# Splitting the stores and reloads of the dense count blocks into four column pieces, with a stored-semaphore per staging buffer and a progress semaphore raised once per piece

A Trainium2 kernel in raw Bass, reviewed for correctness before it was run.

## The reference

~~~python
import numpy as np
import jax
import jax.numpy as jnp
def _softmax(x, axis=-1):
    return jax.nn.softmax(x, axis=axis)
def _gelu(x):
    return jax.nn.gelu(x, approximate=True)
def _silu(x):
    return jax.nn.silu(x)
def _sigmoid(x):
    return jax.nn.sigmoid(x)
def _layernorm(x, axis=-1, eps=1e-05):
    m = jnp.mean(x, axis=axis, keepdims=True)
    v = jnp.var(x, axis=axis, keepdims=True)
    return (x - m) / jnp.sqrt(v + eps)
def _scatter_add(tgt, idx, src, axis=0):
    return tgt.at[idx].add(src)
def _segment_sum(src, seg, n):
    return jax.ops.segment_sum(src, seg, n)
kernel_name = 'mk_gnn_resnorm_d1_gnn_r16_9d0d69'
def setup_inputs(seed: int=0):
    np.random.seed(seed)
    _w = jnp.asarray
    def _rec_inputs():
        import jax
        import jax.numpy as jnp
        _gk = jax.random.key(seed)
        x = -0.0003713 + 1 * jax.random.normal(jax.random.fold_in(_gk, 1), (6250, 256), jnp.float32)
        src = jax.random.randint(jax.random.fold_in(_gk, 2), (100000,), 0, 6250, jnp.int32)
        dst = jax.random.randint(jax.random.fold_in(_gk, 3), (100000,), 0, 6250, jnp.int32)
        _o = jnp.argsort(dst, stable=True)
        src = src[_o]
        dst = dst[_o]
        return (x, src, dst)
    x, src, dst = _rec_inputs()
    def _L0_gnn_setup():
        import jax, jax.numpy as jnp
        import numpy as np
        N_NODES = 3125
        def _gcn_layer(h_in, W, b, src, dst, norm_edge, n_nodes):
            h = h_in @ W
            msg = h[src] * norm_edge[:, None]
            agg = jax.ops.segment_sum(msg, dst, num_segments=n_nodes)
            return agg + b
        key = jax.random.key(seed)
        ks = jax.random.split(key, 8)
        n, c_in, c_out = (N_NODES, 256, 256)
        hid = 2 * c_out
        E = 50000
        x = jax.random.normal(ks[0], (n, c_in), dtype=jnp.float32)
        edge_index = jax.random.randint(ks[1], (2, E), 0, n, dtype=jnp.int64)
        def glorot(k, fan_in, fan_out):
            s = jnp.sqrt(6.0 / (fan_in + fan_out)).astype(jnp.float32)
            return jax.random.uniform(k, (fan_in, fan_out), jnp.float32, -s, s)
        return {'x': x, 'edge_index': edge_index, 'W1': glorot(ks[2], c_in, hid), 'b1': jnp.zeros((hid,), jnp.float32), 'W2': glorot(ks[3], hid, hid), 'b2': jnp.zeros((hid,), jnp.float32), 'W3': glorot(ks[4], hid, c_out), 'b3': jnp.zeros((c_out,), jnp.float32)}
    _L0_gnn_all = _L0_gnn_setup()
    _L0_gnn_in = {k: v for k, v in _L0_gnn_all.items() if k in ('W1', 'b1', 'W2', 'b2', 'W3', 'b3')}
    del _L0_gnn_all
    return {'x': x, 'src': src, 'dst': dst, 'L0_gnn_W1': _L0_gnn_in['W1'], 'L0_gnn_b1': _L0_gnn_in['b1'], 'L0_gnn_W2': _L0_gnn_in['W2'], 'L0_gnn_b2': _L0_gnn_in['b2'], 'L0_gnn_W3': _L0_gnn_in['W3'], 'L0_gnn_b3': _L0_gnn_in['b3']}
def reference(x, src, dst, L0_gnn_W1, L0_gnn_b1, L0_gnn_W2, L0_gnn_b2, L0_gnn_W3, L0_gnn_b3):
    import jax
    import jax.numpy as jnp
    def _L0_gnn_ref(x, edge_index, W1, b1, W2, b2, W3, b3):
        import jax, jax.numpy as jnp
        import numpy as np
        N_NODES = 3125
        def _gcn_layer(h_in, W, b, src, dst, norm_edge, n_nodes):
            h = h_in @ W
            msg = h[src] * norm_edge[:, None]
            agg = jax.ops.segment_sum(msg, dst, num_segments=n_nodes)
            return agg + b
        n = x.shape[0]
        loops = jnp.arange(n, dtype=edge_index.dtype)
        src = jnp.concatenate([edge_index[0], loops])
        dst = jnp.concatenate([edge_index[1], loops])
        deg = jax.ops.segment_sum(jnp.ones_like(dst, dtype=x.dtype), dst, num_segments=n)
        dinv = jnp.where(deg > 0, jax.lax.rsqrt(deg), 0.0)
        norm_edge = dinv[src] * dinv[dst]
        h = x
        for W, b in ((W1, b1), (W2, b2), (W3, b3)):
            h = jax.nn.relu(_gcn_layer(h, W, b, src, dst, norm_edge, n))
        return h
    edge_index = jnp.stack([src, dst])
    x = _layernorm(x + _L0_gnn_ref(x, edge_index, L0_gnn_W1, L0_gnn_b1, L0_gnn_W2, L0_gnn_b2, L0_gnn_W3, L0_gnn_b3), axis=-1)
    return x
_drawn_inputs = setup_inputs
def setup_inputs(seed=0):
    import zlib
    import numpy as np
    out = dict(_drawn_inputs(seed))
    spreads = {'L0_gnn_b1': (0.0, 0.267), 'L0_gnn_b2': (0.0, 0.1), 'L0_gnn_b3': (0.0, 0.1)}
    factors = {'L0_gnn_W1': 8.0}
    for name, (base, spread) in spreads.items():
        noise = np.random.default_rng([zlib.crc32(name.encode()), seed]).standard_normal(out[name].shape)
        drawn = base * np.exp(spread * noise) if base else spread * noise
        out[name] = jnp.asarray(drawn.astype(out[name].dtype))
    for name, factor in factors.items():
        out[name] = (out[name] * factor).astype(out[name].dtype)
    return out
~~~

## The kernel before

This version passed the check below.

Parts that the change does not touch are left out, as marked.

~~~python
from contextlib import ExitStack
import concourse.bass as bass
from concourse import mybir
from concourse.alu_op_type import AluOpType as ALU
F32 = mybir.dt.float32
BF16 = mybir.dt.bfloat16
I32 = mybir.dt.int32
ACT = mybir.ActivationFunctionType
AX = mybir.AxisListType
P = 128
SLOTS = 18
FRONT = 9
GROUPS = [range(0, 1), range(1, 3), range(3, 6), range(6, 9), range(9, 12), range(12, 15), range(15, 18)]
SURE = 16
ORDER = [*range(0, SURE - 1), *range(SURE, SLOTS), SURE - 1]
HOT_DVE = 32
HOT_ACT = 4
HALF = 64
SIDE = 4
HOT = HOT_DVE + HOT_ACT
LAST_PLACES = [(1, 2, 4), (3, 5, 5), (5, 9, 12)]
BIG = 1 << 20
DENSE = 24
QUAD = 4
PARTS = 3
NONE = 255
PAIRS = 8
LN_EPS = 1e-5
def gnn_program(nc, x, src, dst, W1, b1, W2, b2, W3, b3, out):
    N, C = x.shape
    E = src.shape[0]
    HID = W1.shape[1]
    T = -(-N // P)
    LAST = N - (T - 1) * P
    CH = -(-E // P)
    RA = -(-CH // P)
    COLS = RA * P
    WHOLE = E // P
    REST = E - WHOLE * P
    SWEEP = -(-CH // SLOTS)
    HALVES = 2 * T
    LATE = (T - 1) * P
    KC, KH = C // P, HID // P
    WIDTH = [C, HID, C]
    HSTEPS = -(-CH // (2 * HOT))
    XG = 7
    XSTEPS = T // XG
    GATHER = T - DENSE
    CHUNKS = DENSE * P // (P * QUAD)
    SPAN = P * QUAD // HALF
    PER_HALF = HALF // QUAD
    QUADS = T * QUAD
    BUILT_FROM = 5
    OVER = 2 * DENSE - (T - BUILT_FROM)
    SHIFTS = [64, 32, 16, 8, 4, 2, 1]
    X_BY = [(0, 1), (0, 2), (1, 1), (0, 3), (1, 2), (0, 4), (1, 3)]
    assert len(X_BY) == XSTEPS
    assert SWEEP * SLOTS <= COLS and CH + SLOTS <= COLS and 2 * HSTEPS * HOT <= COLS
    assert XG * XSTEPS == T and 1 < REST and 0 < LAST < P
    assert CHUNKS * SPAN == 2 * DENSE and T < HALF and (QUAD - 1) * HALF + T <= NONE and DENSE % 2 == 0
    assert COLS > CH + 1 and 2 * PAIRS == PER_HALF and 2 * CHUNKS == 3 * PAIRS // 2 and OVER == 4 and (T - BUILT_FROM) % 4 == 0 and GATHER == DENSE + 1
    ctx = ExitStack()
    with ctx:
        def sb(name, shape, dt=F32):
            return ctx.enter_context(nc.sbuf_tensor(name, shape, dt))
        def sem(name):
            return ctx.enter_context(nc.semaphore(name))
        table = [nc.dram_tensor(f"table{i}", (T * P, w), F32).ap() for i, w in enumerate(WIDTH)]
        places = nc.dram_tensor("places", (SLOTS, P), I32).ap()
        keys = nc.dram_tensor("keys", (COLS, P), I32).ap()
        built = nc.dram_tensor("built", (DENSE * P, T * P), BF16).ap()
# ... lines 72 to 91 left out
        HOT_WORDS = (HALF + HALVES) * HOT_DVE // 2
# ... lines 93 to 96 left out
        hot_l = works[:, at_l:at_l + PER_HALF * P // 2].bitcast(BF16).rearrange("p (b j) -> p b j", j=P)
        blocks = [works[:, 0:T * P // 2].bitcast(BF16).rearrange("p (h d) -> p h d", d=P),
                  rows_flat[:, SLOTS * C:SLOTS * C + T * P // 2].bitcast(BF16).rearrange("p (h d) -> p h d", d=P)]
        mask_words = sel[0:HALF, :, :].rearrange("p a b -> p (a b)")[:, 2 * P:2 * P + 2 * SPAN * P]
# ... lines 101 to 184 left out
        ps_acc = ctx.enter_context(nc.psum_tensor("ps_acc", [P, HID], F32))
        ps_T = ctx.enter_context(nc.psum_tensor("ps_T", [P, HID], F32))
        ps_h = ctx.enter_context(nc.psum_tensor("ps_h", [P, 512], F32))
        ps_o = ctx.enter_context(nc.psum_tensor("ps_o", [P, HID], F32))
        ps_e = [ctx.enter_context(nc.psum_tensor(f"ps_e{i}", [P, 512], F32)) for i in range(2)]
        ps_d = ctx.enter_context(nc.psum_tensor("ps_d", [P, 512], F32))
        ps_l = ctx.enter_context(nc.psum_tensor("ps_l", [P, 512], F32))
# ... lines 192 to 246 left out
        back_ready = sem("back_ready")
        landed = [sem(f"landed{g}") for g in range(len(GROUPS))]
        opened = sem("opened")
        front_used = sem("front_used")
# ... lines 251 to 271 left out
        chunk_sums = sem("chunk_sums")
        firsts_done = sem("firsts_done")
        keys_made = sem("keys_made")
        keys_out = sem("keys_out")
        key_rows_done = sem("key_rows_done")
        kw_in = sem("kw_in")
        key_ready = sem("key_ready")
        key_turned = sem("key_turned")
        key_kept = sem("key_kept")
        hots_ready = sem("hots_ready")
        pair_built = sem("pair_built")
        pair_kept = sem("pair_kept")
        tile_stored = sem("tile_stored")
        split_step = sem("split_step")
        o_split = sem("o_split")
        part_ready = sem("part_ready")
        blocks_in = [sem(f"blocks_in{b}") for b in range(2)]
        dense_done = sem("dense_done")
        dense_taken = sem("dense_taken")
        own_d_in = sem("own_d_in")
        res_d_in = sem("res_d_in")
        acc_d_used = sem("acc_d_used")
        y_d_ready = sem("y_d_ready")
        y3_d_free = sem("y3_d_free")
        y_d_stored = sem("y_d_stored")
        block = ctx.enter_context(nc.Block())
        def nth(phase, t):
            return phase * T + t
        def nth_window(phase, t, per, w):
            return (phase * T + t) * per + w
# ... lines 302 to 306 left out
        def _(sp):
            def edge_loads(to, of, shift, edges_in):
                cut = [(RA - 1) * P * P + shift, WHOLE * P + shift]
                q = WHOLE - (RA - 1) * P
                sp.dma_start(to[:, 0:RA - 1, :],
                             of[shift:cut[0]].rearrange("(a q p) -> q a p", q=P, p=P)).then_inc(edges_in, 16)
                sp.dma_start(to[0:q, RA - 1, :],
                             of[cut[0]:cut[1]].rearrange("(q p) -> q p", p=P)).then_inc(edges_in, 16)
                sp.dma_start(to[q:q + 1, RA - 1, 0:REST - shift],
                             of[cut[1]:E].rearrange("(q p) -> q p", q=1)).then_inc(edges_in, 16)
            sp.sem_inc(made_free, 1)
            sp.sem_inc(y3_free, 1)
            sp.sem_inc(y3_d_free, 1)
            sp.sem_inc(tile_stored, 32)
            sp.wait_ge(cleared, 1)
            edge_loads(raw_dst, dst, 0, dst_in)
            sp.wait_ge(cleared, 2)
            edge_loads(raw_src, src, 0, src_in)
            sp.wait_ge(cleared, 3)
            edge_loads(raw_next, dst, 1, next_in)
            sp.wait_ge(cleared, 4)
            for g in range(XSTEPS):
                lo_t, hi_t = g * XG, (g + 1) * XG
                n = hi_t - lo_t - (g == XSTEPS - 1)
                sp.dma_start(xs[:, lo_t:lo_t + n, :],
                             x[lo_t * P:(lo_t + n) * P, :].rearrange("(t p) c -> p t c", p=P)).then_inc(x_in, 16)
# ... lines 333 to 344 left out
            def phases(per):
                for phase in range(3):
                    width = WIDTH[phase]
                    if phase == 0:
                        sp.wait_ge(table0_out, 16 * XSTEPS)
                    else:
                        sp.wait_ge(stored, 16 * T * phase)
                    def own_rows(t):
                        sp.wait_ge(acc_used, nth(phase, t) + 1)
                        sp.dma_start(acc[:, 0:width], table[phase][bass.ds(t * P, P), :]).then_inc(own_in, 16)
                    def store(t):
                        sp.wait_ge(made_ready, nth(phase, t) + 1)
                        w = WIDTH[phase + 1]
                        sp.dma_start(table[phase + 1][bass.ds(t * P, P), :], made[:, 0:w]).then_inc(stored, 16)
                        sp.wait_ge(stored, 16 * nth(phase, t) + 16)
                        sp.sem_inc(made_free, 1)
                    def store_built(j, of):
                        sp.wait_ge(pair_kept, 2 * PAIRS * (j + 1) + 2)
                        sp.dma_start(built[bass.ds(j * P, P), :], making[of].rearrange("p h d -> p (h d)")).then_inc(tile_stored, 16)
                    def residual(t, n, before):
                        if before is not None:
                            sp.wait_ge(y_step, 2 * before + 1)
                        sp.dma_start(res[0:n, :], x[bass.ds(t * P, n), :]).then_inc(res_in, 16)
                    def result(t, n):
                        sp.wait_ge(y_ready, t + 1)
                        sp.dma_start(out[bass.ds(t * P, n), :], y3[0:n, :]).then_inc(y_stored, 16)
                        sp.wait_ge(y_stored, 16 * t + 16)
                        sp.sem_inc(y3_free, 1)
                    def dense_rows(j, n, first=False):
                        if not first:
                            sp.wait_ge(acc_d_used, j)
                        sp.dma_start(acc_d, table[2][bass.ds((GATHER + j) * P, P), :]).then_inc(own_d_in, 16)
                        if not first:
                            sp.wait_ge(y_step, 2 * of_dense(j - 1) + 1)
                        sp.dma_start(res_d[0:n, :], x[bass.ds((GATHER + j) * P, n), :]).then_inc(res_d_in, 16)
                    def dense_result(j, n):
                        sp.wait_ge(y_d_ready, j + 1)
                        sp.dma_start(out[bass.ds((GATHER + j) * P, n), :], y3_d[0:n, :]).then_inc(y_d_stored, 16)
                        sp.wait_ge(y_d_stored, 16 * j + 16)
                        sp.sem_inc(y3_d_free, 1)
                    def rows_and_store(t):
                        own_rows(t)
                        store(t - 1)
                    own_rows(0)
                    if phase < 2 and per > 1:
                        with sp.Fori(1, T) as t:
                            rows_and_store(t)
                        store(T - 1)
                    elif phase == 0:
                        with sp.Fori(1, BUILT_FROM) as t:
                            rows_and_store(t)
                        with sp.Fori(0, (T - BUILT_FROM) // 4) as i:
                            for b in range(4):
                                rows_and_store(BUILT_FROM + 4 * i + b)
                                if b % 2 == 1:
                                    store_built(2 * i + b // 2, b // 2)
                        store(T - 1)
                    elif phase == 1:
                        for b in range(OVER):
                            rows_and_store(1 + b)
                            if b % 2 == 1:
                                store_built(DENSE - OVER // 2 + b // 2, b // 2)
                        with sp.Fori(OVER + 1, T) as t:
                            rows_and_store(t)
                        store(T - 1)
                    elif per > 1:
                        residual(0, P, None)
                        with sp.Fori(1, T - 1) as t:
                            own_rows(t)
                            residual(t, P, t - 1)
                            result(t - 1, P)
                        own_rows(T - 1)
                        residual(T - 1, LAST, T - 2)
                        result(T - 2, P)
                        result(T - 1, LAST)
                    else:
# ... lines 421 to 432 left out
                        residual(GATHER - 1, P, of_gather(GATHER - 2))
                        dense_rows(DENSE - 1, LAST)
                        result(GATHER - 2, P)
                        dense_result(DENSE - 2, P)
                        result(GATHER - 1, P)
                        dense_result(DENSE - 1, LAST)
                sp.wait_ge(stored, 16 * 2 * T)
                if per > 1:
                    sp.wait_ge(y_stored, 16 * T)
                else:
                    sp.wait_ge(y_stored, 16 * GATHER)
                    sp.wait_ge(y_d_stored, 16 * DENSE)
            sp.wait_ge(control_done, 1)
            general = sp.value_load(general_i[0:1, 0:1], min_val=0, max_val=1)
# ... lines 447 to 451 left out
        def _(pool):
# ... lines 453 to 477 left out
            def window(phase, v, need, nodes=T * P):
                pool.wait_ge(front_idx, v + 1)
                pool.sem_inc(pool_step, 1)
                if need is None:
                    gather(phase, 0, nodes)
# ... lines 483 to 535 left out
        def _(v_):
# ... lines 537 to 571 left out
            with v_.Fori(0, HSTEPS) as i:
                for b in range(2):
                    v_.wait_ge(hot_used, 2 * i + b + 1)
                    c0 = (2 * i + b) * HOT
                    def aside(of, wide):
                        return of[:, bass.ds(c0, HOT_DVE)].rearrange("p (k c) -> p k c", c=SIDE).unsqueeze(2).broadcast_to(
                            [P, HOT_DVE // SIDE, wide, SIDE])
# ... lines 579 to 624 left out
            ins.then_inc(key_rows_done, 1)
            def prepare(n, t, base, part):
                if part == 0:
                    v_.wait_ge(front_used, n + 1)
                elif not isinstance(n, int) or n > 0:
                    v_.wait_ge(opened, n + 1)
                k = part * FRONT
                v.tensor_copy(idx[:, k:k + FRONT], srcT[:, bass.ds(base + k, FRONT)]).then_inc((front_idx, back_idx)[part], 1)
                v.scalar_tensor_tensor(sel[:, k:k + FRONT, :],
                                       numbers.unsqueeze(1).broadcast_to([P, FRONT, P]),
                                       firsts[:, bass.ds(t, 1)],
                                       dstT[:, bass.ds(base + k, FRONT)].unsqueeze(2).broadcast_to([P, FRONT, P]),
                                       ALU.add, ALU.is_equal).then_inc((front_ready, back_ready)[part], 1)
            v.tensor_scalar(tile_i[:, :], srcT[:, 0:SLOTS], P.bit_length() - 1, None, ALU.arith_shift_right)
            step(v.memset(src_dinv[:, :], 0.0))
# ... lines 640 to 649 left out
            for g, group in enumerate(GROUPS):
                if group[0] < FRONT:
                    v_.wait_ge(landed[g], 16 * len(group))
            v.tensor_tensor(rows[:, 0:FRONT, 0:C], rows[:, 0:FRONT, 0:C],
                            src_dinv[:, 0:FRONT].unsqueeze(2).broadcast_to([P, FRONT, C]), ALU.mult).then_inc(front_scaled, 1)
# ... lines 655 to 677 left out
            def early_and_late():
# ... lines 679 to 686 left out
                step(v.tensor_scalar(early_dst[:, :], above[:, 1, :], 1, None, ALU.subtract))
            def prepare_early(n, part):
                if part == 0:
                    v_.wait_ge(front_used, n + 1)
                else:
                    v_.wait_ge(window_done, n)
                k = part * FRONT
                v.tensor_copy(idx[:, k:k + FRONT], early_src[:, k:k + FRONT]).then_inc((front_idx, back_idx)[part], 1)
                v.tensor_tensor(sel[:, k:k + FRONT, :], numbers.unsqueeze(1).broadcast_to([P, FRONT, P]),
                                early_dst[:, k:k + FRONT].unsqueeze(2).broadcast_to([P, FRONT, P]),
                                ALU.is_equal).then_inc((front_ready, back_ready)[part], 1)
            def take_sum(phase, n, tile, first):
                v_.wait_ge(window_done, n + 1)
                if first:
                    v_.wait_ge(own_in, 16 * (tile + 1))
                w = WIDTH[phase]
                v.tensor_tensor(acc[:, 0:w], ps_acc[:, 0:w], acc[:, 0:w], ALU.add).then_inc(sum_taken, 1)
            def normalize(acc_, t, used, used_to, res_, res_in_, n, seq, y3_, y3_free_, ready):
                v.scalar_tensor_tensor(y1[:, :], acc_, dinv[:, bass.ds(t, 1)], b3b[:, :], ALU.mult, ALU.add).then_inc(used, 1)
                v_.wait_ge(used, used_to)
                v_.wait_ge(res_in_, 16 * (n + 1))
# ... lines 708 to 710 left out
                v_.wait_ge(y_step, 2 * seq + 2)
                v_.sem_inc(dve_step, 1)
                v.bn_aggr(mv[:, :], stats[:, :]).then_inc(var_ready, 1)
                v_.wait_ge(sd_ready, seq + 1)
                v.reciprocal(rstd[:, :], sd[:, :]).then_inc(var_ready, 1)
                v_.wait_ge(var_ready, 2 * seq + 2)
                v_.wait_ge(y3_free_, n + 1)
                v.tensor_scalar(y3_, y2[:, :], mv[:, 0:1], rstd[:, 0:1], ALU.subtract, ALU.mult).then_inc(ready, 1)
            def finish(t, taken, seq):
                v_.wait_ge(sum_taken, taken)
                normalize(acc[:, 0:C], t, acc_used, nth(2, t) + 2, res[:, :], res_in, t, seq, y3[:, :], y3_free, y_ready)
            def take_dense(j, into):
                v_.wait_ge(dense_done, j + 1)
                v_.wait_ge(own_d_in, 16 * (j + 1))
                v.tensor_tensor(acc_d, ps_dense[into], acc_d, ALU.add).then_inc(dense_taken, 1)
            def finish_dense(j, seq):
                v_.wait_ge(dense_taken, j + 3)
                normalize(acc_d, GATHER + j, acc_d_used, j + 1, res_d, res_d_in, j, seq, y3_d, y3_d_free, y_d_ready)
            def split(t):
                v_.wait_ge(made_ready, nth(1, t) + 1)
                top, mid, low = (parts[:, bass.ds(t, 1), i, :].rearrange("p a c -> p (a c)") for i in range(PARTS))
                v.tensor_scalar(top, ps_o[:, 0:C], dinv[:, bass.ds(t, 1)], None, ALU.mult).then_inc(split_step, 1)
                v_.wait_ge(split_step, 2 * t + 1)
                v.scalar_tensor_tensor(ps_split, ps_o[:, 0:C], dinv[:, bass.ds(t, 1)], top,
                                       ALU.mult, ALU.subtract).then_inc(o_split, 1)
                v_.wait_ge(o_split, t + 2)
# ... lines 737 to 753 left out
            def one_hots(i):
                v_.wait_ge(pair_built, PAIRS * i + 1)
                at = bass.ds(i * PER_HALF, PER_HALF)
                v.tensor_tensor(hot_j, j_numbers.unsqueeze(1).broadcast_to([P, PER_HALF, QUADS]),
                                lo[:, at].unsqueeze(2).broadcast_to([P, PER_HALF, QUADS]), ALU.is_equal)
                v.tensor_tensor(hot_l, numbers.unsqueeze(1).broadcast_to([P, PER_HALF, P]),
                                hi[:, at].unsqueeze(2).broadcast_to([P, PER_HALF, P]), ALU.is_equal).then_inc(hots_ready, 1)
            def base_of(t):
                return v_.value_load(base_i[0:1, bass.ds(t, 1)], min_val=0, max_val=CH - 1)
            def one_window():
                def steady(phase, t, hots=None):
# ... lines 765 to 784 left out
                steady(0, 4)
                v_.wait_ge(key_kept, len(key_banks))
                with v_.Fori(BUILT_FROM, T) as t:
                    steady(0, t, t - BUILT_FROM)
                to_next(0)
                steady(1, 1, T - BUILT_FROM)
                with v_.Fori(2, OVER + 1) as t:
                    steady(1, t, T - BUILT_FROM - 1 + t)
                    split(t - 2)
                with v_.Fori(OVER + 1, T) as t:
                    steady(1, t)
                    split(t - 2)
# ... lines 797 to 800 left out
                finish(0, nth(2, 0) + 2, 0)
                def pair(t, into):
                    steady(2, t)
                    take_dense(t - 2, into)
# ... lines 805 to 815 left out
            def sweeps():
                def tile_sweep(phase, t, prepared=False):
                    tile = nth(phase, t)
                    def one(w, first, prepared=False):
                        n = nth_window(phase, t, SWEEP, w)
                        if not prepared:
# ... lines 822 to 840 left out
        def _(act):
# ... lines 842 to 857 left out
            with act.Fori(0, HSTEPS) as i:
                for b in range(2):
# ... lines 860 to 862 left out
                    for c in range(HOT_ACT):
                        nc.scalar.activation(away[:, b, c, 0:HALF], steps_f[:, 0:HALF], ACT.Abs, bias=lo[:, bass.ds(c0 + c, 1)], scale=-1.0)
                        last = nc.scalar.activation(away[:, b, c, HALF:], steps_f[:, 0:HALVES], ACT.Abs,
                                                    bias=hi[:, bass.ds(c0 + c, 1)], scale=-1.0)
                    last.then_inc(away_done, 1)
                    act.wait_ge(away_done, 2 * i + b + 1)
# ... lines 869 to 883 left out
            for k in range(FRONT, SLOTS):
                for g, group in enumerate(GROUPS):
                    if k == group[0]:
                        act.wait_ge(landed[g], 16 * len(group))
                ins = nc.scalar.activation(rows[:, k, 0:C], rows[:, k, 0:C], ACT.Copy, scale=src_dinv[:, k:k + 1])
            ins.then_inc(back_scaled, 1)
            act.sem_inc(acc_used, 1)
            act.sem_inc(pair_kept, 2)
            act.wait_ge(weights_in, 16 * 6)
            def scale(phase, t, per):
                n = nth(phase, t)
                w = WIDTH[phase]
                act.wait_ge(sum_taken, (n + 1) * per + 1)
                act.sem_inc(act_step, 1)
                nc.scalar.activation(agg[:, 0:w], acc[:, 0:w], ACT.Copy, scale=dinv[:, bass.ds(t, 1)]).then_inc(agg_ready, 1)
                act.wait_ge(agg_ready, n + 1)
                act.sem_inc(acc_used, 1)
            def relu_T(ps, bias, m):
                nc.scalar.activation(hT[:, m * P:(m + 1) * P], ps, ACT.Relu,
                                     bias=bias[:, m:m + 1]).then_inc(hT_ready, 1)
            def tile(phase, t, per, built_half=None, at_end=False):
                n = nth(phase, t)
                scale(phase, t, per)
                def keep(*gs):
                    if built_half is not None:
                        keep_pairs(*built_half, range(*gs))
                if not at_end:
                    keep(0, PAIRS // 2)
# ... lines 912 to 926 left out
                act.wait_ge(made_free, n + 1)
                act.sem_inc(act_step, 1)
                nc.scalar.activation(made[:, 0:w], ps_o[:, 0:w], ACT.Copy, scale=dinv[:, bass.ds(t, 1)]).then_inc(made_ready, 1)
                if at_end:
                    keep(0, PAIRS)
            def keep_keys():
                for i, bank in enumerate(key_banks):
                    act.wait_ge(key_turned, i + 1)
                    for c in range(PAIRS // 2):
                        to, at = divmod(i * PAIRS // 2 + c, CHUNKS)
                        ins = nc.scalar.activation((lo, hi)[to][:, at * P:(at + 1) * P], bank[:, c * P:(c + 1) * P], ACT.Copy)
                    ins.then_inc(key_kept, 1)
            def keep_pairs(i, j, of, part, gs):
                for g in gs:
                    act.wait_ge(pair_built, PAIRS * i + g + 2)
                    if g == 0 and part == 0:
                        act.wait_ge(tile_stored, 16 * (j + 1))
                        act.sem_inc(act_step, 1)
                    at = part * HALF + 2 * QUAD * g
                    nc.scalar.activation(making[of][:, :, at:at + 2 * QUAD].rearrange("p h (b d) -> p h b d", b=2),
                                         built_banks[g % 2][:, 0:2 * QUADS].rearrange("p (b h d) -> p h b d", b=2, d=QUAD),
                                         ACT.Copy).then_inc(pair_kept, 1)
            def load_blocks(j, into):
                act.dma_start(blocks[into].rearrange("p h d -> p (h d)"), built[bass.ds(j * P, P), :]).then_inc(blocks_in[into], 16)
            def deviation(t):
                act.wait_ge(var_ready, 2 * t + 1)
                nc.scalar.activation(sd[:, :], mv[:, 1:2], ACT.Sqrt, bias=eps[:, 0:1]).then_inc(sd_ready, 1)
            def one_window():
                with act.Fori(0, 3) as t:
                    tile(0, t, 1)
                keep_keys()
                tile(0, 3, 1)
                def four(i, first, phase):
                    for b in range(4):
                        tile(phase, first + b, 1, (4 * i + b, 2 * i + b // 2, b // 2, b % 2),
                             isinstance(i, int) and phase == 0 and b == 3)
                FOURS = (T - BUILT_FROM) // 4
                with act.Fori(0, FOURS - 1) as i:
                    four(i, BUILT_FROM - 1 + 4 * i, 0)
                four(FOURS - 1, T - 5, 0)
                tile(0, T - 1, 1)
                four(FOURS, 0, 1)
                with act.Fori(OVER, T) as t:
                    tile(1, t, 1)
                act.wait_ge(tile_stored, 16 * (DENSE + 2))
                load_blocks(0, 0)
                load_blocks(1, 1)
                deviation(0)
                def two(j, more):
                    for into in range(2):
                        if more:
                            act.wait_ge(dense_done, j + into + 1)
                            load_blocks(j + into + 2, into)
                        deviation(of_gather(j + into + 1))
                        deviation(of_dense(j + into))
                with act.Fori(0, DENSE // 2 - 1) as i:
                    two(2 * i, True)
                two(DENSE - 2, False)
            def sweeps():
                for phase in range(2):
                    with act.Fori(0, T) as t:
                        tile(phase, t, SWEEP)
                with act.Fori(0, T) as t:
                    deviation(t)
            act.wait_ge(control_done, 1)
# ... lines 992 to 997 left out
        def _(pe):
            mm = nc.tensor.matmul
            pe.sem_inc(hot_used, 2)
            pe.sem_inc(front_used, 1)
            pe.sem_inc(sum_taken, 1)
            pe.sem_inc(pair_built, 1)
            pe.sem_inc(o_split, 1)
            pe.sem_inc(dense_taken, 2)
            pe.wait_ge(ident_done, 1)
            def turn_edges(of, floated, turned_, kept, blocks):
                pe.wait_ge(floated, 1)
                for a in blocks:
                    if a >= 2:
                        pe.wait_ge(kept, a - 1)
                    nc.tensor.transpose(ps_e[a % 2][:, 0:P], of[:, a * P:(a + 1) * P], ident[:, :]).then_inc(turned_, 1)
            turn_edges(dst_f, dst_float, edge_turned, edge_kept, range(RA))
            pe.wait_ge(edge_kept, RA)
# ... lines 1015 to 1017 left out
            with pe.Fori(0, HSTEPS) as i:
                for b in range(2):
                    n = 2 * i + b + 1
                    def add(place, tile):
                        return mm(ps_d[0:HALF, 0:HALVES], place, tile, start=False, stop=False, skip_group_check=True)
                    pe.wait_ge(hot_made_v, n)
                    for c in range(HOT_DVE):
# ... lines 1025 to 1054 left out
            mm(ps_T[:, 0:T + 3], ones[:, :], counts[:, :], start=True, stop=True).then_inc(counts_done, 1)
            def slots(phase, n, ks, first, need=None, beside=None):
                w = WIDTH[phase]
                for k in ks:
                    if beside is not None:
                        beside(k)
                    for g, s in enumerate(GROUPS):
                        if k == next(o for o in ORDER if o in s):
                            pe.wait_ge(landed[g], 16 * len(s) * (n + 1))
                    if k == 0:
                        pe.wait_ge(front_ready, n + 1)
# ... lines 1066 to 1068 left out
                    if need is not None and k >= SURE:
                        with pe.If(need >= k):
                            mm(ps_acc[:, 0:w], sel[:, k, :], rows_of[phase][:, k, 0:w], start=False, stop=False)
                        continue
                    ins = mm(ps_acc[:, 0:w], sel[:, k, :], first if k == 0 else rows_of[phase][:, k, 0:w],
                             start=(k == 0), stop=(k == ORDER[-1]))
                    if k == 0:
# ... lines 1076 to 1078 left out
                    if k == ORDER[-1]:
                        ins.then_inc(window_done, 1)
            def turn(phase, t):
                n = nth(phase, t)
                pe.wait_ge(agg_ready, n + 1)
# ... lines 1084 to 1105 left out
            def turn_keys():
                pe.wait_ge(key_ready, 1)
                for i in range(2 * CHUNKS):
                    bank, at = divmod(i, PAIRS // 2)
                    of, c = divmod(i, CHUNKS)
                    if at == 0 and bank == 2:
                        pe.wait_ge(key_kept, 1)
                    ins = nc.tensor.transpose(key_banks[bank][:, at * P:(at + 1) * P],
                                              key_f[:, c, :] if of == 0 else kw_f[:, c, P:2 * P], ident[:, :])
                    if at == PAIRS // 2 - 1:
                        ins.then_inc(key_turned, 1)
            def build(i, g):
                if g == 0:
                    pe.wait_ge(hots_ready, i + 1)
                pe.wait_ge(pair_kept, PAIRS * i + g + 1)
                for b in range(2):
                    ins = mm(built_banks[g % 2][:, b * QUADS:(b + 1) * QUADS], hot_l[:, 2 * g + b, :], hot_j[:, 2 * g + b, :],
                             start=True, stop=True)
                ins.then_inc(pair_built, 1)
            def dense(i, into, hs):
                j = 2 * i + into
                for h in hs:
                    if h == 0:
                        pe.wait_ge(blocks_in[into], 16 * (i + 1))
                        pe.wait_ge(dense_taken, j + 1)
                    counts_of = blocks[into][:, h, :]
                    for i in range(PARTS):
                        ins = mm(ps_dense[into], counts_of, parts[:, h, i, :], start=(h == 0 and i == 0),
                                 stop=(h == T - 1 and i == PARTS - 1))
                    if h == T - 1:
                        ins.then_inc(dense_done, 1)
            def one_window():
                def steady(phase, t, places, beside=None):
                    n = nth(phase, t)
                    need = pe.value_load(need_i[0:1, bass.ds(t, 1)], min_val=0, max_val=99)
                    at = pe.value_load(slot0_i[0:1, bass.ds(t, 1)], min_val=0, max_val=SLOTS - 1)
                    first = rows_of[phase][:, bass.ds(at, 1), 0:WIDTH[phase]].rearrange("p a w -> p (a w)")
                    at_turn, at_hidden, at_product = places
                    slots(phase, n, ORDER[0:at_turn], first, None, beside)
                    if phase < 2:
                        turn(phase, t - 1)
                    slots(phase, n, ORDER[at_turn:at_hidden], None, need, beside)
                    if phase == 0:
# ... lines 1149 to 1153 left out
                def building(i, start=1):
# ... lines 1155 to 1158 left out
                    return beside
                def with_dense(i, into):
                    def beside(k):
                        at = ORDER.index(k)
                        dense(i, into, range(at * T // SLOTS, (at + 1) * T // SLOTS))
                    return beside
                def first_window(phase):
# ... lines 1166 to 1170 left out
                PLACES = [(5, 9, 12), (5, 9, SLOTS)]
# ... lines 1172 to 1179 left out
                steady(0, 4, PLACES[0])
                with pe.Fori(BUILT_FROM, T - 1) as t:
                    steady(0, t, PLACES[0], building(t - BUILT_FROM))
                steady(0, T - 1, LAST_PLACES[0], building(T - 1 - BUILT_FROM, LAST_PLACES[0][2] + 1))
                turn(0, T - 1)
                hidden(T - 1)
                product(0, T - 1)
                first_window(1)
                with pe.Fori(1, OVER + 1) as t:
                    steady(1, t, PLACES[1], building(T - BUILT_FROM - 1 + t))
                with pe.Fori(OVER + 1, T - 1) as t:
                    steady(1, t, PLACES[1])
                steady(1, T - 1, LAST_PLACES[1])
                turn(1, T - 1)
                product(1, T - 1, True)
                first_window(2)
                pe.wait_ge(part_ready, T)
                with pe.Fori(0, DENSE // 2) as i:
                    for into in range(2):
                        steady(2, 2 * i + into + 1, LAST_PLACES[2], with_dense(i, into))
            def sweeps():
                def rest(phase, t, w0):
                    with pe.Fori(w0, SWEEP) as w:
                        slots(phase, nth_window(phase, t, SWEEP, w), ORDER, rows_of[phase][:, 0, 0:WIDTH[phase]])
                    if phase < 2:
                        turn(phase, t)
                        if phase == 0:
                            hidden(t)
# ... lines 1208 to 1222 left out
_INS = ['x', 'src', 'dst', 'L0_gnn_W1', 'L0_gnn_b1', 'L0_gnn_W2', 'L0_gnn_b2', 'L0_gnn_W3', 'L0_gnn_b3']
def kernel(**inputs):
# ... lines 1225 to 1230 left out
    for name in _INS:
        a = _np.ascontiguousarray(inputs[name])
        arrays[f"in_{name}_dram"] = a
        args.append(nc.dram_tensor(f"in_{name}_dram", a.shape, _mybir.dt.from_np(a.dtype), kind="ExternalInput").ap())
    out = nc.dram_tensor("out_0_dram", inputs["x"].shape, _mybir.dt.float32, kind="ExternalOutput").ap()
# ... lines 1236 to 1239 left out
~~~

## The change

Each dense block is 49 sub-blocks wide and used to move between SBUF and DRAM in one large transfer. The change cuts it into the four `PIECES`, so that built tiles are stored as small DMAs spread over two window trips on the sync queue. In the last phase, each piece of a block buffer is refilled as soon as TensorE has finished with that piece. `tile_stored` becomes one semaphore per staging buffer, and `dense_done` becomes `dense_piece`, which rises four times per block.

~~~diff
--- before.py
+++ after.py
@@ -24,8 +24,9 @@
 QUAD = 4
 PARTS = 3
 NONE = 255
 PAIRS = 8
+PIECES = [(0, 13), (13, 25), (25, 37), (37, 49)]
 LN_EPS = 1e-5
 def gnn_program(nc, x, src, dst, W1, b1, W2, b2, W3, b3, out):
     N, C = x.shape
     E = src.shape[0]
@@ -280,14 +281,14 @@
         key_kept = sem("key_kept")
         hots_ready = sem("hots_ready")
         pair_built = sem("pair_built")
         pair_kept = sem("pair_kept")
-        tile_stored = sem("tile_stored")
+        tile_stored = [sem(f"tile_stored{b}") for b in range(2)]
         split_step = sem("split_step")
         o_split = sem("o_split")
         part_ready = sem("part_ready")
         blocks_in = [sem(f"blocks_in{b}") for b in range(2)]
-        dense_done = sem("dense_done")
+        dense_piece = sem("dense_piece")
         dense_taken = sem("dense_taken")
         own_d_in = sem("own_d_in")
         res_d_in = sem("res_d_in")
         acc_d_used = sem("acc_d_used")
@@ -316,9 +317,10 @@
                              of[cut[1]:E].rearrange("(q p) -> q p", q=1)).then_inc(edges_in, 16)
             sp.sem_inc(made_free, 1)
             sp.sem_inc(y3_free, 1)
             sp.sem_inc(y3_d_free, 1)
-            sp.sem_inc(tile_stored, 32)
+            for of in range(2):
+                sp.sem_inc(tile_stored[of], 16 * len(PIECES))
             sp.wait_ge(cleared, 1)
             edge_loads(raw_dst, dst, 0, dst_in)
             sp.wait_ge(cleared, 2)
             edge_loads(raw_src, src, 0, src_in)
@@ -357,11 +359,13 @@
                         w = WIDTH[phase + 1]
                         sp.dma_start(table[phase + 1][bass.ds(t * P, P), :], made[:, 0:w]).then_inc(stored, 16)
                         sp.wait_ge(stored, 16 * nth(phase, t) + 16)
                         sp.sem_inc(made_free, 1)
-                    def store_built(j, of):
+                    def store_built(j, of, piece):
                         sp.wait_ge(pair_kept, 2 * PAIRS * (j + 1) + 2)
-                        sp.dma_start(built[bass.ds(j * P, P), :], making[of].rearrange("p h d -> p (h d)")).then_inc(tile_stored, 16)
+                        lo_h, hi_h = PIECES[piece]
+                        sp.dma_start(built[bass.ds(j * P, P), lo_h * P:hi_h * P],
+                                     making[of][:, lo_h:hi_h, :].rearrange("p h d -> p (h d)")).then_inc(tile_stored[of], 16)
                     def residual(t, n, before):
                         if before is not None:
                             sp.wait_ge(y_step, 2 * before + 1)
                         sp.dma_start(res[0:n, :], x[bass.ds(t * P, n), :]).then_inc(res_in, 16)
@@ -381,31 +385,35 @@
                         sp.wait_ge(y_d_ready, j + 1)
                         sp.dma_start(out[bass.ds((GATHER + j) * P, n), :], y3_d[0:n, :]).then_inc(y_d_stored, 16)
                         sp.wait_ge(y_d_stored, 16 * j + 16)
                         sp.sem_inc(y3_d_free, 1)
-                    def rows_and_store(t):
+                    def rows_and_store(t, *pieces):
                         own_rows(t)
+                        if pieces:
+                            store_built(pieces[0], pieces[1], pieces[2])
                         store(t - 1)
+                        if pieces:
+                            store_built(pieces[0], pieces[1], pieces[2] + 1)
                     own_rows(0)
                     if phase < 2 and per > 1:
                         with sp.Fori(1, T) as t:
                             rows_and_store(t)
                         store(T - 1)
                     elif phase == 0:
                         with sp.Fori(1, BUILT_FROM) as t:
                             rows_and_store(t)
-                        with sp.Fori(0, (T - BUILT_FROM) // 4) as i:
+                        rows_and_store(BUILT_FROM)
+                        rows_and_store(BUILT_FROM + 1)
+                        with sp.Fori(0, (T - BUILT_FROM) // 4 - 1) as i:
                             for b in range(4):
-                                rows_and_store(BUILT_FROM + 4 * i + b)
-                                if b % 2 == 1:
-                                    store_built(2 * i + b // 2, b // 2)
+                                rows_and_store(BUILT_FROM + 4 * i + b + 2, 2 * i + b // 2, b // 2, b % 2 * 2)
+                        for b in range(2):
+                            rows_and_store(T - 2 + b, DENSE - OVER // 2 - 2, 0, b * 2)
                         store(T - 1)
                     elif phase == 1:
-                        for b in range(OVER):
-                            rows_and_store(1 + b)
-                            if b % 2 == 1:
-                                store_built(DENSE - OVER // 2 + b // 2, b // 2)
-                        with sp.Fori(OVER + 1, T) as t:
+                        for b in range(OVER + 2):
+                            rows_and_store(1 + b, DENSE - OVER // 2 - 1 + b // 2, 1 - b // 2 % 2, b % 2 * 2)
+                        with sp.Fori(OVER + 3, T) as t:
                             rows_and_store(t)
                         store(T - 1)
                     elif per > 1:
                         residual(0, P, None)
@@ -719,9 +727,9 @@
             def finish(t, taken, seq):
                 v_.wait_ge(sum_taken, taken)
                 normalize(acc[:, 0:C], t, acc_used, nth(2, t) + 2, res[:, :], res_in, t, seq, y3[:, :], y3_free, y_ready)
             def take_dense(j, into):
-                v_.wait_ge(dense_done, j + 1)
+                v_.wait_ge(dense_piece, len(PIECES) * (j + 1))
                 v_.wait_ge(own_d_in, 16 * (j + 1))
                 v.tensor_tensor(acc_d, ps_dense[into], acc_d, ALU.add).then_inc(dense_taken, 1)
             def finish_dense(j, seq):
                 v_.wait_ge(dense_taken, j + 3)
@@ -935,20 +943,22 @@
                     for c in range(PAIRS // 2):
                         to, at = divmod(i * PAIRS // 2 + c, CHUNKS)
                         ins = nc.scalar.activation((lo, hi)[to][:, at * P:(at + 1) * P], bank[:, c * P:(c + 1) * P], ACT.Copy)
                     ins.then_inc(key_kept, 1)
-            def keep_pairs(i, j, of, part, gs):
+            def keep_pairs(i, turn, of, part, gs):
                 for g in gs:
                     act.wait_ge(pair_built, PAIRS * i + g + 2)
                     if g == 0 and part == 0:
-                        act.wait_ge(tile_stored, 16 * (j + 1))
+                        act.wait_ge(tile_stored[of], 16 * len(PIECES) * (turn + 1))
                         act.sem_inc(act_step, 1)
                     at = part * HALF + 2 * QUAD * g
                     nc.scalar.activation(making[of][:, :, at:at + 2 * QUAD].rearrange("p h (b d) -> p h b d", b=2),
                                          built_banks[g % 2][:, 0:2 * QUADS].rearrange("p (b h d) -> p h b d", b=2, d=QUAD),
                                          ACT.Copy).then_inc(pair_kept, 1)
-            def load_blocks(j, into):
-                act.dma_start(blocks[into].rearrange("p h d -> p (h d)"), built[bass.ds(j * P, P), :]).then_inc(blocks_in[into], 16)
+            def load_blocks(j, into, piece):
+                lo_h, hi_h = PIECES[piece]
+                act.dma_start(blocks[into][:, lo_h:hi_h, :].rearrange("p h d -> p (h d)"),
+                              built[bass.ds(j * P, P), lo_h * P:hi_h * P]).then_inc(blocks_in[into], 16)
             def deviation(t):
                 act.wait_ge(var_ready, 2 * t + 1)
                 nc.scalar.activation(sd[:, :], mv[:, 1:2], ACT.Sqrt, bias=eps[:, 0:1]).then_inc(sd_ready, 1)
             def one_window():
@@ -957,9 +967,9 @@
                 keep_keys()
                 tile(0, 3, 1)
                 def four(i, first, phase):
                     for b in range(4):
-                        tile(phase, first + b, 1, (4 * i + b, 2 * i + b // 2, b // 2, b % 2),
+                        tile(phase, first + b, 1, (4 * i + b, i, b // 2, b % 2),
                              isinstance(i, int) and phase == 0 and b == 3)
                 FOURS = (T - BUILT_FROM) // 4
                 with act.Fori(0, FOURS - 1) as i:
                     four(i, BUILT_FROM - 1 + 4 * i, 0)
@@ -967,17 +977,20 @@
                 tile(0, T - 1, 1)
                 four(FOURS, 0, 1)
                 with act.Fori(OVER, T) as t:
                     tile(1, t, 1)
-                act.wait_ge(tile_stored, 16 * (DENSE + 2))
-                load_blocks(0, 0)
-                load_blocks(1, 1)
+                for of in range(2):
+                    act.wait_ge(tile_stored[of], 16 * len(PIECES) * (DENSE // 2 + 1))
+                for into in range(2):
+                    for piece in range(len(PIECES)):
+                        load_blocks(into, into, piece)
                 deviation(0)
                 def two(j, more):
                     for into in range(2):
-                        if more:
-                            act.wait_ge(dense_done, j + into + 1)
-                            load_blocks(j + into + 2, into)
+                        for piece in range(len(PIECES)):
+                            if more:
+                                act.wait_ge(dense_piece, len(PIECES) * (j + into) + piece + 1)
+                                load_blocks(j + into + 2, into, piece)
                         deviation(of_gather(j + into + 1))
                         deviation(of_dense(j + into))
                 with act.Fori(0, DENSE // 2 - 1) as i:
                     two(2 * i, True)
@@ -1125,16 +1138,16 @@
             def dense(i, into, hs):
                 j = 2 * i + into
                 for h in hs:
                     if h == 0:
-                        pe.wait_ge(blocks_in[into], 16 * (i + 1))
+                        pe.wait_ge(blocks_in[into], 16 * len(PIECES) * (i + 1))
                         pe.wait_ge(dense_taken, j + 1)
                     counts_of = blocks[into][:, h, :]
                     for i in range(PARTS):
                         ins = mm(ps_dense[into], counts_of, parts[:, h, i, :], start=(h == 0 and i == 0),
                                  stop=(h == T - 1 and i == PARTS - 1))
-                    if h == T - 1:
-                        ins.then_inc(dense_done, 1)
+                    if h in [hi_h - 1 for _, hi_h in PIECES]:
+                        ins.then_inc(dense_piece, 1)
             def one_window():
                 def steady(phase, t, places, beside=None):
                     n = nth(phase, t)
                     need = pe.value_load(need_i[0:1, bass.ds(t, 1)], min_val=0, max_val=99)
~~~

## The check

The check is the build for the chip, then a run in the instruction-level simulator with its race detector on. The run must end, and the outputs must be finite and agree with the reference within bounds. The ways it can end:

A. it passes
B. a data race: two accesses to the same memory (SBUF, PSUM or DRAM) that nothing orders, a PSUM bank conflict among them
C. a semaphore race: a wait that different increments can meet, or an increment or clear that is not ordered with a wait and can change what the wait sees
D. deadlock or hang: instructions wait on each other for ever, whether the build finds the cycle, the simulator stops, or the run times out
E. NaN or inf turns up in an output or on the way
F. wrong values: finite, but they differ from the reference by more than the check allows
G. a read of memory that was never written or still holds another tile's data, or an access out of bounds
H. the build refuses the kernel: no space, an operand or instruction that the hardware rules do not allow, or a check of the builder such as low-precision accumulation
I. the chip stops the program with an error

## The review, before the run

T = 49, DENSE = 24, BUILT_FROM = 5, OVER = 4, so 48 halves are built. Half n is kept by ACT in phase-0 `tile(0, n+4)` for n ≤ 43, and in `tile(1, 0..3)` for n = 44..47.

**Coverage of the stores.**
- Phase 0 runs t = 1..4, then 5 and 6, then ten trips with t = 7+4i+b (7..46), then 47 and 48. The trips store j = 0..19, and the last two steps store j = 20 with `of` 0.
- Phase 1 runs b = 0..5, giving t = 1..6, j = 21, 22, 23 and `of` = 1, 0, 1. The loop then starts at 7. No t is skipped or repeated.
- `b % 2 * 2` and its successor give pieces 0,1 then 2,3. `PIECES` tiles 0..49 without a gap.

**`making[of]`: ACT writes, SP's DMA reads.**
- RAW: the wait is `pair_kept >= 16*(j+1)+2`, with an initial 2. Tile 2i is stored from t = 7+4i, after `own_rows` has waited for scale(6+4i), and ACT finished keeping half 4i+1 in tile(0, 4i+5). The wait is therefore nearly free.
- The `at_end` half 43 is kept in tile(0,47), before scale(1,0), which `own_rows(1)` of phase 1 needs.
- WAR: ACT waits for `64*(turn+1)`. The start value is 64 and each earlier tile in that buffer adds 64, so all four DMAs must have landed. The next tile's DMAs need `pair_kept` from behind this wait, so they cannot fill the count early.
- At `four(11, 0, 1)`, each buffer has had 11 tiles: 0..20 even and 1..21 odd. The final wait of 64·13 = 832 equals 64 + 12·64.

**Deadlock through the later stores.** This is the tightest point.
- In tile(0, 4+4i), ACT waits for piece 3 of tile 2i−2. SP issues that piece after `store(3+4i)` within t = 4+4i.
- That step needs scale(3+4i) and made(3+4i), both earlier in ACT's order. SP needs nothing from the stalled tile.
- The same holds for buffer 1 with t = 6+4i. Across the phases, tile 20 finishes after `store(47)` and is needed in tile(1,0). Tile 21 finishes after phase 1's `store(1)` and is needed in tile(1,2). There is no cycle.

**`blocks[into]`: ACT's DMA writes, PE reads.** This place deserves the least trust, because the buffer is refilled in the middle of a sum.
- PE increments `dense_piece` on the last matmul of h = 12, 24, 36 and 48. Matmuls complete in order (the Trainium skill, "TensorE: Matmul & The Clock Gate"), so the count also covers every earlier read.
- ACT waits for `4*(j+into)+piece+1` before it overwrites exactly that range. Later ranges are disjoint bytes.
- `blocks_in[into]` gains 64 per block, and PE waits for 64·(i+1) at h = 0. Pieces of the next block are issued only after PE has passed that wait, so they cannot stand in for a missing piece.
- The inner `for i in range(PARTS)` shadows `i`, but h = 0 comes first in its call and `j` is computed before the loop.
- `beside(k)` runs before the `pe.If`, so the increments are unconditional.

**`dense_piece` on DVE.** Waiting for 4·(j+1) is the old `dense_done >= j+1`. ACT reaches its deviations at the same point as before, after the fourth piece, so that order gains no cycle.

**`built` in DRAM.** The first reload follows both waits of 832, so every piece of every tile is written first. These waits also still precede `deviation(0)` and the reuse of `works` and `rows_flat` as blocks.

**Shapes.** `[:, lo_h:hi_h, :]` is contiguous, so merging `(h d)` is legal. Both sides are 128 rows of 1664 or 1536 bf16. The largest dynamic j is 23.

**Build.** There is one more semaphore, and more dynamic DMAs per loop (10 to 16 on SP, 2 to 8 on ACT). Register pressure and a forgotten use in the omitted lines are the remaining doubts.

**Numerics.** The matmul order and the data are unchanged.

Chances: A 90, B 3, C 2, D 2, E 0.3, F 0.7, G 0.5, H 1.3, I 0.2.

Forecast: A

## The result

The version passed the check. It also gave the right result on a Trainium2 chip.

## An earlier try

An earlier version of this change failed with a semaphore race:

~~~text
SemaphoreRace: Activation (I-3201) waits for semaphore $191 tile_stored >= 192, which can be met by SP (I-229) (incremented it to 176), SP (I-247) (incremented it to 192) and also by SP (I-229) (incremented it to 176), SP (I-271) (incremented it to 208): on hardware the wait may pass after either.
~~~

From that version to this one:

~~~diff
--- before.py
+++ after.py
@@ -276,19 +276,19 @@
         keys_out = sem("keys_out")
         key_rows_done = sem("key_rows_done")
         kw_in = sem("kw_in")
         key_ready = sem("key_ready")
         key_turned = sem("key_turned")
         key_kept = sem("key_kept")
         hots_ready = sem("hots_ready")
         pair_built = sem("pair_built")
         pair_kept = sem("pair_kept")
-        tile_stored = sem("tile_stored")
+        tile_stored = [sem(f"tile_stored{b}") for b in range(2)]
         split_step = sem("split_step")
         o_split = sem("o_split")
         part_ready = sem("part_ready")
         blocks_in = [sem(f"blocks_in{b}") for b in range(2)]
         dense_piece = sem("dense_piece")
         dense_taken = sem("dense_taken")
         own_d_in = sem("own_d_in")
         res_d_in = sem("res_d_in")
         acc_d_used = sem("acc_d_used")
@@ -312,19 +312,20 @@
                 sp.dma_start(to[:, 0:RA - 1, :],
                              of[shift:cut[0]].rearrange("(a q p) -> q a p", q=P, p=P)).then_inc(edges_in, 16)
                 sp.dma_start(to[0:q, RA - 1, :],
                              of[cut[0]:cut[1]].rearrange("(q p) -> q p", p=P)).then_inc(edges_in, 16)
                 sp.dma_start(to[q:q + 1, RA - 1, 0:REST - shift],
                              of[cut[1]:E].rearrange("(q p) -> q p", q=1)).then_inc(edges_in, 16)
             sp.sem_inc(made_free, 1)
             sp.sem_inc(y3_free, 1)
             sp.sem_inc(y3_d_free, 1)
-            sp.sem_inc(tile_stored, 2 * 16 * len(PIECES))
+            for of in range(2):
+                sp.sem_inc(tile_stored[of], 16 * len(PIECES))
             sp.wait_ge(cleared, 1)
             edge_loads(raw_dst, dst, 0, dst_in)
             sp.wait_ge(cleared, 2)
             edge_loads(raw_src, src, 0, src_in)
             sp.wait_ge(cleared, 3)
             edge_loads(raw_next, dst, 1, next_in)
             sp.wait_ge(cleared, 4)
             for g in range(XSTEPS):
                 lo_t, hi_t = g * XG, (g + 1) * XG
@@ -357,19 +358,19 @@
                         sp.wait_ge(made_ready, nth(phase, t) + 1)
                         w = WIDTH[phase + 1]
                         sp.dma_start(table[phase + 1][bass.ds(t * P, P), :], made[:, 0:w]).then_inc(stored, 16)
                         sp.wait_ge(stored, 16 * nth(phase, t) + 16)
                         sp.sem_inc(made_free, 1)
                     def store_built(j, of, piece):
                         sp.wait_ge(pair_kept, 2 * PAIRS * (j + 1) + 2)
                         lo_h, hi_h = PIECES[piece]
                         sp.dma_start(built[bass.ds(j * P, P), lo_h * P:hi_h * P],
-                                     making[of][:, lo_h:hi_h, :].rearrange("p h d -> p (h d)")).then_inc(tile_stored, 16)
+                                     making[of][:, lo_h:hi_h, :].rearrange("p h d -> p (h d)")).then_inc(tile_stored[of], 16)
                     def residual(t, n, before):
                         if before is not None:
                             sp.wait_ge(y_step, 2 * before + 1)
                         sp.dma_start(res[0:n, :], x[bass.ds(t * P, n), :]).then_inc(res_in, 16)
                     def result(t, n):
                         sp.wait_ge(y_ready, t + 1)
                         sp.dma_start(out[bass.ds(t * P, n), :], y3[0:n, :]).then_inc(y_stored, 16)
                         sp.wait_ge(y_stored, 16 * t + 16)
                         sp.sem_inc(y3_free, 1)
@@ -937,23 +938,23 @@
                 if at_end:
                     keep(0, PAIRS)
             def keep_keys():
                 for i, bank in enumerate(key_banks):
                     act.wait_ge(key_turned, i + 1)
                     for c in range(PAIRS // 2):
                         to, at = divmod(i * PAIRS // 2 + c, CHUNKS)
                         ins = nc.scalar.activation((lo, hi)[to][:, at * P:(at + 1) * P], bank[:, c * P:(c + 1) * P], ACT.Copy)
                     ins.then_inc(key_kept, 1)
-            def keep_pairs(i, j, of, part, gs):
+            def keep_pairs(i, turn, of, part, gs):
                 for g in gs:
                     act.wait_ge(pair_built, PAIRS * i + g + 2)
                     if g == 0 and part == 0:
-                        act.wait_ge(tile_stored, 16 * len(PIECES) * (j + 1))
+                        act.wait_ge(tile_stored[of], 16 * len(PIECES) * (turn + 1))
                         act.sem_inc(act_step, 1)
                     at = part * HALF + 2 * QUAD * g
                     nc.scalar.activation(making[of][:, :, at:at + 2 * QUAD].rearrange("p h (b d) -> p h b d", b=2),
                                          built_banks[g % 2][:, 0:2 * QUADS].rearrange("p (b h d) -> p h b d", b=2, d=QUAD),
                                          ACT.Copy).then_inc(pair_kept, 1)
             def load_blocks(j, into, piece):
                 lo_h, hi_h = PIECES[piece]
                 act.dma_start(blocks[into][:, lo_h:hi_h, :].rearrange("p h d -> p (h d)"),
                               built[bass.ds(j * P, P), lo_h * P:hi_h * P]).then_inc(blocks_in[into], 16)
@@ -961,29 +962,30 @@
                 act.wait_ge(var_ready, 2 * t + 1)
                 nc.scalar.activation(sd[:, :], mv[:, 1:2], ACT.Sqrt, bias=eps[:, 0:1]).then_inc(sd_ready, 1)
             def one_window():
                 with act.Fori(0, 3) as t:
                     tile(0, t, 1)
                 keep_keys()
                 tile(0, 3, 1)
                 def four(i, first, phase):
                     for b in range(4):
-                        tile(phase, first + b, 1, (4 * i + b, 2 * i + b // 2, b // 2, b % 2),
+                        tile(phase, first + b, 1, (4 * i + b, i, b // 2, b % 2),
                              isinstance(i, int) and phase == 0 and b == 3)
                 FOURS = (T - BUILT_FROM) // 4
                 with act.Fori(0, FOURS - 1) as i:
                     four(i, BUILT_FROM - 1 + 4 * i, 0)
                 four(FOURS - 1, T - 5, 0)
                 tile(0, T - 1, 1)
                 four(FOURS, 0, 1)
                 with act.Fori(OVER, T) as t:
                     tile(1, t, 1)
-                act.wait_ge(tile_stored, 16 * len(PIECES) * (DENSE + 2))
+                for of in range(2):
+                    act.wait_ge(tile_stored[of], 16 * len(PIECES) * (DENSE // 2 + 1))
                 for into in range(2):
                     for piece in range(len(PIECES)):
                         load_blocks(into, into, piece)
                 deviation(0)
                 def two(j, more):
                     for into in range(2):
                         for piece in range(len(PIECES)):
                             if more:
                                 act.wait_ge(dense_piece, len(PIECES) * (j + into) + piece + 1)
~~~

## Why

The change holds because every count that now rises in steps of a piece has one semaphore per buffer, or is raised by TensorE matmuls, which complete in order. Each refill also waits for exactly the range it overwrites.

**One `tile_stored` per staging buffer.** The earlier try decides this place. It had one semaphore for both buffers, starting at 128, and ACT waited for `16 * len(PIECES) * (j + 1)`, which is 192 for tile 2.
- In the first trip of SP's phase-0 loop (i = 0) the increments in code order are 144, 160, 176 and 192 for the four pieces of tile 0, then 208 for piece 0 of tile 1.
- By that count the tool's I-229, I-247 and I-271 are piece 2 and piece 3 of tile 0 and piece 0 of tile 1.
- Piece 0 of tile 1 follows `own_rows(9)`, which needs only the `scale` of `tile(0, 8)`. In ACT's code that `scale` stands before the `tile_stored` wait of the same tile.
- Tile 1 could therefore be in flight while ACT still waited for tile 0. Its piece could stand in for piece 3 of tile 0, and ACT would overwrite `making[0]` during a store.

Now tile 1 counts on `tile_stored[1]`. The next increments of `tile_stored[0]` come from tile 2. They need `sp.wait_ge(pair_kept, 2 * PAIRS * (j + 1) + 2)`, which is 50 and lies behind ACT's wait for 128. Only the four pieces of tile 0 can lift 64 to 128.

**The later stores close no cycle.**
- ACT's order is `tile(0, 7)`, then the scale of `tile(0, 8)`, then the wait for tile 0.
- SP's order in the step t = 8 is `own_rows(8)`, piece 2, `store(7)`, piece 3. From ACT this needs the scale of tile 7, the `made` of `tile(0, 7)` and a `pair_kept` of 18, which `tile(0, 5)` reaches, all earlier in ACT's code.
- The same offset repeats every four tiles, and for buffer 1 at t = 10 against `tile(0, 10)`.
- One step later, piece 3 would stand after `store(8)`. That needs the end of `tile(0, 8)`, behind the wait, so both engines would stop (not run).

**Refill in the middle of a sum.**
- PE increments `dense_piece` on the last matmul of h = 12, 24, 36 and 48. Matmuls complete in program order (Trainium skill, "TensorE: Matmul & The Clock Gate"), so the count covers all earlier reads of that piece.
- ACT waits for `len(PIECES) * (j + into) + piece + 1` before it loads the same columns. Without the `+ 1` it could overwrite a piece still being read (not run).
- `blocks_in[into]` was already per buffer. PE waits for all 64 of a block at h = 0, and the refill of that buffer starts only after a count from that block's own matmuls.
- One shared counter would have let pieces of block j + 2 stand in for block j + 1, the earlier fault again (not run).

**DRAM.** Both final waits ask for 64 · 13 = 832, which is 64 plus twelve tiles of 64. All of `built` has landed before the first `load_blocks`.

**Not settled.** The version before also used one `tile_stored` for both buffers and passed. Its two stores stood two steps apart, and between them on the same queue stood a `store(t)` with its wait on `stored`, which may have ordered them. In the earlier try no such wait stood between piece 3 of tile 0 and piece 0 of tile 1, and the tool's message swaps just those two while I-229, before a `store(t)`, stays in both orders. No run isolates this. No run isolates the refill by pieces or the store offset, and speed was not shown.

## On a chip

The version gave the right result on a Trainium2 chip, but that shows only the DMA timing of that run. By the Trainium skill, "DMA: Bandwidth & Descriptors", a DMA's increments arrive from engines that finish independently, and where two DMAs in flight share one semaphore, a wait for the first one's count can pass before the first has landed. The four pieces of a tile share one here, and ACT waits for their total. Safety under other timings therefore rests on the ordering in the code and on the race detector's pass.

## The review in hindsight

The forecast was right. The step that decided it is in the review's section on `making[of]`: "The next tile's DMAs need `pair_kept` from behind this wait, so they cannot fill the count early." That property is what the earlier try lacked, since its shared counter also took the other buffer's pieces. The deadlock paragraph put what `store(3+4i)` needs before the waiting tile in ACT's code order, and that order stands.

One weakness is real. The review gave the least trust to `blocks[into]`, while the place that failed in the earlier try was the store counter. It never said that the other buffer's pieces may be in flight during ACT's wait, so it did not show why one shared semaphore would fail here. The line to read was `own_rows(t)` before `store_built(pieces[0], pieces[1], pieces[2])`: it lets tile 1 start once the scale of `tile(0, 8)` is done.

## What to carry to other kernels

When one DMA is cut into pieces, list every DMA that may be in flight on its semaphore while a wait is open. If a piece for another buffer that the wait does not count can be in flight beside the counted ones, the total no longer tells which bytes have landed; give each buffer its own semaphore, as here. Then check that the wait asks for all the pieces of the transfer, and that the buffer's next increments are issued only behind the wait itself or behind another wait for that same total. When stores are moved to later loop steps, write both engines' code orders side by side and confirm that the moved store needs nothing behind the wait it satisfies.
